# A change to a kernel

A Trainium2 kernel in Tile. Each change is traced through the code before it is run; then its result is given, and at the end why.

## The reference

~~~python
import numpy as np
import jax
import jax.numpy as jnp
def _softmax(x, axis=-1):
    return jax.nn.softmax(x, axis=axis)
def _gelu(x):
    return jax.nn.gelu(x, approximate=True)
def _silu(x):
    return jax.nn.silu(x)
def _sigmoid(x):
    return jax.nn.sigmoid(x)
def _layernorm(x, axis=-1, eps=1e-05):
    m = jnp.mean(x, axis=axis, keepdims=True)
    v = jnp.var(x, axis=axis, keepdims=True)
    return (x - m) / jnp.sqrt(v + eps)
def _scatter_add(tgt, idx, src, axis=0):
    return tgt.at[idx].add(src)
def _segment_sum(src, seg, n):
    return jax.ops.segment_sum(src, seg, n)
kernel_name = 'mk_prb_d1_jaxref_r4_046dae'
def setup_inputs(seed: int=0):
    np.random.seed(seed)
    _w = jnp.asarray
    def _L0_attn_setup():
        import jax, jax.numpy as jnp
        import numpy as np
        D_MODEL = 1024
        N_HEADS = 32
        HEAD_DIM = D_MODEL // N_HEADS
        CLIP_QKV = 8.0
        ALIBI_BIAS_MAX = 8.0
        LN_EPS = 1e-05
        def _alibi_slopes(n_heads: int, bias_max: float) -> jnp.ndarray:
            next_pow2 = 2 ** int(np.ceil(np.log2(n_heads)))
            m = np.arange(1, next_pow2 + 1, dtype=np.float32) * (bias_max / next_pow2)
            slopes = 1.0 / np.power(2.0, m)
            if next_pow2 != n_heads:
                slopes = np.concatenate([slopes[1::2], slopes[::2]])[:n_heads]
            return jnp.asarray(slopes)
        def _layer_norm(x, w, b):
            mu = jnp.mean(x, axis=-1, keepdims=True)
            var = jnp.mean(jnp.square(x - mu), axis=-1, keepdims=True)
            return (x - mu) * jax.lax.rsqrt(var + LN_EPS) * w + b
        key = jax.random.key(seed)
        ks = jax.random.split(key, 3)
        B, S = (1, 512)
        hidden_states = jax.random.normal(ks[0], (B, S, D_MODEL), dtype=jnp.float32)
        Wqkv = jax.random.normal(ks[1], (3 * D_MODEL, D_MODEL), dtype=jnp.float32) * 0.02
        Wout = jax.random.normal(ks[2], (D_MODEL, D_MODEL), dtype=jnp.float32) * 0.02
        return {'hidden_states': hidden_states, 'Wqkv': Wqkv, 'q_ln_w': jnp.ones((D_MODEL,), jnp.float32), 'q_ln_b': jnp.zeros((D_MODEL,), jnp.float32), 'k_ln_w': jnp.ones((D_MODEL,), jnp.float32), 'k_ln_b': jnp.zeros((D_MODEL,), jnp.float32), 'Wout': Wout}
    _L0_attn_in = _L0_attn_setup()
    def _L0_ffn_setup():
        import jax, jax.numpy as jnp
        import numpy as np
        def binarize_weight(W):
            alpha = jnp.mean(jnp.abs(W), axis=tuple(range(1, W.ndim)), keepdims=True)
            return alpha * jnp.sign(W)
        key = jax.random.key(seed)
        k1, k2, k3 = jax.random.split(key, 3)
        B, S, D_IN, D_OUT = (4, 512, 1024, 1024)
        x = jax.random.normal(k1, (B, S, D_IN), dtype=jnp.float32)
        weight_real = jax.random.normal(k2, (D_OUT, D_IN), dtype=jnp.float32)
        bias = jax.random.normal(k3, (D_OUT,), dtype=jnp.float32)
        return {'x': x, 'weight_real': weight_real, 'bias': bias}
    _L0_ffn_in = _L0_ffn_setup()
    _d = {'L0_attn_hidden_states': _L0_attn_in['hidden_states'], 'L0_attn_Wqkv': _L0_attn_in['Wqkv'], 'L0_attn_q_ln_w': _L0_attn_in['q_ln_w'], 'L0_attn_q_ln_b': _L0_attn_in['q_ln_b'], 'L0_attn_k_ln_w': _L0_attn_in['k_ln_w'], 'L0_attn_k_ln_b': _L0_attn_in['k_ln_b'], 'L0_attn_Wout': _L0_attn_in['Wout'], 'L0_ffn_weight_real': _L0_ffn_in['weight_real'], 'L0_ffn_bias': _L0_ffn_in['bias']}
    _x0 = _d['L0_attn_hidden_states']
    _d['L0_attn_hidden_states'] = jax.random.normal(jax.random.fold_in(jax.random.key(seed), 1), (2, 1024, 1024), dtype=_x0.dtype)
    del _x0
    return _d
def reference(L0_attn_hidden_states, L0_attn_Wqkv, L0_attn_q_ln_w, L0_attn_q_ln_b, L0_attn_k_ln_w, L0_attn_k_ln_b, L0_attn_Wout, L0_ffn_weight_real, L0_ffn_bias):
    def _L0_attn_ref(hidden_states, Wqkv, q_ln_w, q_ln_b, k_ln_w, k_ln_b, Wout):
        import jax, jax.numpy as jnp
        import numpy as np
        D_MODEL = 1024
        N_HEADS = 32
        HEAD_DIM = D_MODEL // N_HEADS
        CLIP_QKV = 8.0
        ALIBI_BIAS_MAX = 8.0
        LN_EPS = 1e-05
        def _alibi_slopes(n_heads: int, bias_max: float) -> jnp.ndarray:
            next_pow2 = 2 ** int(np.ceil(np.log2(n_heads)))
            m = np.arange(1, next_pow2 + 1, dtype=np.float32) * (bias_max / next_pow2)
            slopes = 1.0 / np.power(2.0, m)
            if next_pow2 != n_heads:
                slopes = np.concatenate([slopes[1::2], slopes[::2]])[:n_heads]
            return jnp.asarray(slopes)
        def _layer_norm(x, w, b):
            mu = jnp.mean(x, axis=-1, keepdims=True)
            var = jnp.mean(jnp.square(x - mu), axis=-1, keepdims=True)
            return (x - mu) * jax.lax.rsqrt(var + LN_EPS) * w + b
        B, S, _ = hidden_states.shape
        qkv = jnp.einsum('bsd,ed->bse', hidden_states, Wqkv)
        qkv = jnp.clip(qkv, -CLIP_QKV, CLIP_QKV)
        q, k, v = jnp.split(qkv, [D_MODEL, 2 * D_MODEL], axis=-1)
        q = _layer_norm(q, q_ln_w, q_ln_b)
        k = _layer_norm(k, k_ln_w, k_ln_b)
        q = q.reshape(B, S, N_HEADS, HEAD_DIM)
        k = k.reshape(B, S, N_HEADS, HEAD_DIM)
        v = v.reshape(B, S, N_HEADS, HEAD_DIM)
        scale = HEAD_DIM ** (-0.5)
        scores = jnp.einsum('bqhd,bkhd->bhqk', q, k) * scale
        slopes = _alibi_slopes(N_HEADS, ALIBI_BIAS_MAX)
        pos = jnp.arange(S)
        rel = (pos[None, :] - pos[:, None]).astype(jnp.float32)
        scores = scores + slopes[None, :, None, None] * rel[None, None]
        causal = pos[None, :] <= pos[:, None]
        scores = jnp.where(causal[None, None], scores, jnp.float32(-1e+30))
        probs = jax.nn.softmax(scores, axis=-1)
        out = jnp.einsum('bhqk,bkhd->bqhd', probs, v).reshape(B, S, D_MODEL)
        return jnp.einsum('bsd,ed->bse', out, Wout)
    def _L0_ffn_ref(x, weight_real, bias):
        import jax, jax.numpy as jnp
        import numpy as np
        def binarize_weight(W):
            alpha = jnp.mean(jnp.abs(W), axis=tuple(range(1, W.ndim)), keepdims=True)
            return alpha * jnp.sign(W)
        W = binarize_weight(weight_real)
        return jnp.einsum('bsi,oi->bso', x, W) + bias
    x = L0_attn_hidden_states
    xn = _layernorm(x, axis=-1)
    x = x + _L0_attn_ref(xn, L0_attn_Wqkv, L0_attn_q_ln_w, L0_attn_q_ln_b, L0_attn_k_ln_w, L0_attn_k_ln_b, L0_attn_Wout) + _L0_ffn_ref(xn, L0_ffn_weight_real, L0_ffn_bias)
    return x
_drawn_inputs = setup_inputs
def setup_inputs(seed=0):
    import zlib
    import numpy as np
    out = dict(_drawn_inputs(seed))
    spreads = {'L0_attn_q_ln_w': (1.0, 0.6),
     'L0_attn_q_ln_b': (0.0, 0.8),
     'L0_attn_k_ln_w': (1.0, 0.6),
     'L0_attn_k_ln_b': (0.0, 0.8)}
    factors = {'L0_attn_Wqkv': 8.0, 'L0_attn_Wout': 8.0}
    for name, (base, spread) in spreads.items():
        noise = np.random.default_rng([zlib.crc32(name.encode()), seed]).standard_normal(out[name].shape)
        drawn = base * np.exp(spread * noise) if base else spread * noise
        out[name] = jnp.asarray(drawn.astype(out[name].dtype))
    for name, factor in factors.items():
        out[name] = (out[name] * factor).astype(out[name].dtype)
    return out
~~~

## The kernel

This version passes the check below.

~~~python
from contextlib import ExitStack
import concourse.bass as bass
import concourse.tile as tile
from concourse import mybir
from concourse.masks import make_identity
from concourse._compat import with_exitstack
FP = mybir.dt.float32
FR = mybir.dt.float32r
BF = mybir.dt.bfloat16
AF = mybir.ActivationFunctionType
ALU = mybir.AluOpType
AX = mybir.AxisListType
N_HEADS = 32
HEAD_DIM = 32
CLIP_QKV = 8.0
ALIBI_BIAS_MAX = 8.0
EPS = 1e-5
MASKED = -3.0e38
LOWEST = -3.4e38
@with_exitstack
def parallel_block_kernel(
    ctx: ExitStack,
    tc: tile.TileContext,
    x: bass.AP,
    wqkv_t: bass.AP,
    q_w: bass.AP,
    q_b: bass.AP,
    k_w: bass.AP,
    k_b: bass.AP,
    wout_t: bass.AP,
    wffn_t: bass.AP,
    bias: bass.AP,
    out: bass.AP,
):
    nc = tc.nc
    B, S, D = x.shape
    P = 128
    NT = S // P
    NC = D // P
    HALF = 512
    NH2 = D // HALF
    G = 4
    NQB = S // HALF
    NQ = HALF // P
    LAG = 9
    RING = 28
    AHEAD, BEHIND = 70, 24
    ONE, SHORT, TURN = 0.915, 1.03, 0.55
    BEFORE = 0.4
    PART, FOLD, SWITCH = 0.95 / 512, 0.3 / 512, 0.1
    QK_SCALE = HEAD_DIM ** (-0.5)
    slopes = [2.0 ** (-(h + 1) * ALIBI_BIAS_MAX / N_HEADS) for h in range(N_HEADS)]
    ctx.enter_context(tc.manual_schedule())
    const = ctx.enter_context(tc.tile_pool(name="const", bufs=1))
    pair_pool = ctx.enter_context(tc.tile_pool(name="pair", bufs=2))
    wpool = ctx.enter_context(tc.tile_pool(name="w", bufs=RING))
    group = ctx.enter_context(tc.tile_pool(name="group", bufs=3))
    work = ctx.enter_context(tc.tile_pool(name="work", bufs=2))
    small = ctx.enter_context(tc.tile_pool(name="small", bufs=4))
    dram = ctx.enter_context(tc.tile_pool(name="dram", bufs=2, space=bass.MemoryType.DRAM))
    ps_s = ctx.enter_context(tc.tile_pool(name="ps_s", bufs=7, space=bass.MemoryType.PSUM))
    ps_o = ctx.enter_context(tc.tile_pool(name="ps_o", bufs=1, space=bass.MemoryType.PSUM))
    nc.scalar.preload_act_table_set("natural_log_exp_and_others")
    ident = const.tile([P, P], FP, tag="ident", name="ident")
    make_identity(nc, ident)
    ident_b = const.tile([P, P], BF, tag="ident_b", name="ident_b")
    nc.vector.tensor_copy(ident_b, ident)
    ones_b = const.tile([P, P], BF, tag="ones_b", name="ones_b")
    nc.vector.memset(ones_b, 1.0)
    ones = const.tile([P, HEAD_DIM], FP, tag="ones", name="ones")
    nc.vector.memset(ones, 1.0)
    mean_w = const.tile([P, P], FP, tag="mean_w", name="mean_w")
    nc.vector.memset(mean_w, 1.0 / D)
    eps_t = const.tile([P, 1], FP, tag="eps", name="eps_t")
    nc.vector.memset(eps_t, EPS)
    NO = NT
    rel = const.tile([P, S], FP, tag="rel", name="rel")
    behind = const.tile([P, P], FP, tag="behind", name="behind")
    pos = const.tile([P, G, NQ], FP, tag="pos", name="pos")
    off = const.tile([P, NO], FP, tag="off", name="off")
    kpos = const.tile([P, N_HEADS, NO], FP, tag="kpos", name="kpos")
    inv_q = const.tile([P, NC], FP, tag="inv_q", name="inv_q")
    lnp = const.tile([P, 4, NC], FP, tag="lnp", name="lnp")
    lnq = const.tile([P, 2, NC], FP, tag="lnq", name="lnq")
    shift_b = const.tile([P, NQ, P], BF, tag="shift", name="shift_b")
    def constants():
        for j, src in enumerate((q_w, q_b, k_w, k_b)):
            nc.sync.dma_start(lnp[:, j, :], src)
        yield 0.0
        nc.gpsimd.iota(
            rel,
            pattern=[[1, S]],
            base=-(S - P),
            channel_multiplier=-1,
            allow_small_or_imprecise_dtypes=True,
        )
        nc.gpsimd.affine_select(
            out=rel,
            in_=rel,
            compare_op=ALU.is_ge,
            fill=MASKED,
            base=S - P,
            pattern=[[-1, S]],
            channel_multiplier=1,
        )
        nc.gpsimd.memset(behind, 0.0)
        nc.gpsimd.affine_select(
            out=behind,
            in_=behind,
            compare_op=ALU.is_ge,
            fill=MASKED,
            base=0,
            pattern=[[1, P]],
            channel_multiplier=-1,
        )
        nc.gpsimd.iota(
            pos,
            pattern=[[0, G], [P, NQ]],
            base=-(HALF // 2),
            channel_multiplier=1,
            allow_small_or_imprecise_dtypes=True,
        )
        nc.gpsimd.iota(
            off,
            pattern=[[P, NO]],
            base=-(NT - NT // NQB) * P - HALF // 2,
            channel_multiplier=1,
            allow_small_or_imprecise_dtypes=True,
        )
        for h in range(N_HEADS):
            if h % 2 == 0:
                yield 0.0
            nc.gpsimd.tensor_scalar(kpos[:, h, :], off, slopes[h], None, ALU.mult)
            r0 = HEAD_DIM * (h % G)
            nc.vector.memset(
                inv_q[r0 : r0 + HEAD_DIM, h // G : h // G + 1], QK_SCALE / slopes[h]
            )
        for j in range(2):
            nc.vector.tensor_tensor(lnq[:, j, :], lnp[:, j, :], inv_q, ALU.mult)
        nc.gpsimd.memset(shift_b, 0.0)
    W = {}
    NI = NC // 2
    ORDER = ("11", "21", "t2", "t3", "t4", "t1", "22")
    kept = {}
    todo = []
    room = [0]
    def half(n):
        return slice(n * HALF, (n + 1) * HALF)
    def plan_load(what, block, c, src):
        def do():
            w = wpool.tile([P, HALF], FP, tag="w", name=f"w_{what}_{block}_{c}")
            nc.sync.dma_start(w, src() if callable(src) else src)
            W[what, block, c] = w
        todo.append((1, do))
    def plan_sum(what, to, a, b, c):
        def do():
            more = W[what, b, c]
            if to == "t3":
                w = W.pop((what, b, c))
            else:
                w = wpool.tile([P, HALF], FP, tag="w", name=f"w_{what}_{to}_{c}")
            eng = nc.vector if what == "k0" and to in ("t1", "t2") else nc.gpsimd
            eng.tensor_tensor(w, W[what, a, c], more, ALU.add)
            W[what, to, c] = w
        todo.append((int(to != "t3"), do))
    def plan_store(what, to, c):
        def do():
            name = f"{what[0]}{to}{c}"
            d = dram.tile([P, HALF], FP, tag=f"w{name}", name=f"wd_{name}", bufs=1)
            nc.gpsimd.dma_start(d, W[what, to, c])
            kept[name] = d
        todo.append((0, do))
    def block_of(src, e0, block):
        r = (int(block[0]) - 1) * HALF
        return src[r : r + HALF, e0 : e0 + D][:, half(int(block[1]) - 1)]
    def plan_again(what, src, e0):
        for block in ORDER:
            for c in range(NI):
                if block[0] == "t":
                    at = lambda name=f"{what[0]}{block}{c}": kept[name]
                else:
                    at = block_of(src, e0, block)[c * P : (c + 1) * P, :]
                plan_load(what, block, c, at)
    later = []
    def plan_first(what, src, e0):
        def put(block, c):
            plan_load(what, block, c, block_of(src, e0, block)[c * P : (c + 1) * P, :])
        start = what == "k0"
        for block in ("11", "21"):
            for c in range(NI):
                put(block, c)
            while later:
                plan_store(*later.pop(0))
        if start:
            for c in range(NI):
                for block in ("12", "22"):
                    put(block, c)
        for c in range(NI + 2):
            if c < NI and not start:
                for block in ("12", "22"):
                    put(block, c)
            if 0 < c <= NI:
                plan_sum(what, "t1", "11", "12", c - 1)
                plan_sum(what, "t2", "22", "t1", c - 1)
                plan_sum(what, "t3", "22", "12", c - 1)
            if c > 1:
                for to in ("t1", "t2", "t3"):
                    later.append((what, to, c - 2))
            while later and not start:
                plan_store(*later.pop(0))
        for c in range(NI + 1):
            if c < NI:
                plan_sum(what, "t4", "21", "t2", c)
            if c > 0:
                later.append((what, "t4", c - 1))
            while later and not start:
                plan_store(*later.pop(0))
    for b in range(B):
        for what, e0 in (("k", D), ("q", 0), ("v", 2 * D)):
            (plan_first if b == 0 else plan_again)(f"{what}{b}", wqkv_t, e0)
    sg = {}
    def plan_signs(n, c):
        def do():
            w = wpool.tile([P, HALF], FP, tag="w", name=f"w_f_{n}_{c}")
            nc.sync.dma_start(w, wffn_t[c * P : (c + 1) * P, half(n)])
            W["f", n, c] = w
            sg[n, c] = wpool.tile([P, HALF], FR, tag="w", name=f"sg_{n}_{c}")
        todo.append((2, do))
    for n in range(NH2):
        for c in range(NC):
            plan_signs(n, c)
    plan_again("o", wout_t, 0)
    def load_weights(count):
        room[0] += count
        while todo and todo[0][0] <= room[0]:
            cost, do = todo.pop(0)
            room[0] -= cost
            do()
    done = set()
    sides = []
    def advance_sides():
        time = 0.0
        for s in list(sides):
            cost = next(s, None)
            if cost is None:
                sides.remove(s)
            else:
                time += cost
        return time
    def io_tile(name):
        return work.tile([P, D], FP, tag="io", name=name, bufs=5)
    def raw_tile(name):
        return work.tile([P, D], FP, tag="raw", name=name, bufs=4)
    def half_tile(name):
        return work.tile([P, HALF], FP, tag="half", name=name, bufs=2)
    def score_bank(name):
        return ps_s.tile([P, HALF], FP, tag="s", name=name)
    def fill_tile(name):
        return score_bank(name)
    def tokens(t):
        return slice(t * P, (t + 1) * P)
    kd, qd, vd, od, xd = ({} for _ in range(5))
    for b in range(B):
        for what, d in (("k", kd), ("q", qd), ("o", od)):
            d[b] = dram.tile([NC, P, S], FP, tag=f"{what}d", name=f"{what}d_{b}")
        for p in range(NT // 2):
            xd[b, p] = dram.tile([P, 8, NI, P], FP, tag=f"xd{p}", name=f"xd_{b}_{p}")
        vd[b] = dram.tile([S, D], FP, tag="vd", name=f"vd_{b}")
    A11, A12, A22, S3, S1, S2, S4 = range(7)
    A21 = S3
    FACTOR = {"11": A11, "21": A12, "t2": S2, "t3": S3, "t4": A22, "t1": S1, "22": S4}
    def pair_tile(name):
        return pair_pool.tile([P, 7, NI, P], FP, tag="pair", name=name)
    def add_up(pr, eng, c0, c1):
        def at(k):
            return pr[:, k, c0:c1, :]
        eng.tensor_tensor(at(S1), at(A21), at(A22), ALU.subtract)
        eng.tensor_tensor(at(S2), at(S1), at(A11), ALU.subtract)
        eng.tensor_tensor(at(S4), at(A12), at(S2), ALU.add)
        eng.tensor_tensor(at(S3), at(A11), at(A21), ALU.subtract)
    def seven(pr, name, what, last, take, blocks=ORDER):
        for block in blocks:
            ps = fill_tile(f"mm_{name}_{block}")
            for c in range(NI):
                nc.tensor.matmul(
                    ps,
                    pr[:, FACTOR[block], c, :],
                    W[what, block, c],
                    start=(c == 0),
                    stop=(c == NI - 1),
                )
                if last:
                    load_weights(1)
                if c < NI - 1:
                    yield ONE
            take(block, ps)
            yield ONE
    def combine(name, ra, rb, ready):
        h = {}
        def plus(dst, ps, other):
            nc.vector.tensor_tensor(dst, ps, other, ALU.add)
        def less(dst, ps, other):
            nc.vector.tensor_tensor(dst, ps, other, ALU.subtract)
        def take(block, ps):
            if block == "11":
                h["u"] = half_tile(f"u_{name}")
                nc.scalar.copy(h["u"], ps)
            elif block == "21":
                plus(ra[:, half(0)], ps, h["u"])
            elif block == "t2":
                plus(h["u"], ps, h["u"])
            elif block == "t3":
                h["u3"] = half_tile(f"u3_{name}")
                plus(h["u3"], ps, h["u"])
            elif block == "t4":
                plus(rb[:, half(0)], ps, h["u3"])
            elif block == "t1":
                less(rb[:, half(1)], ps, h.pop("u3"))
                less(h["u"], ps, h["u"])
                ready(1, rb)
            else:
                plus(ra[:, half(1)], ps, h.pop("u"))
                ready(0, ra)
        return take
    def stats_of(src, what):
        stats = small.tile([P, NH2, 6], FP, tag="stats", name=f"stats_{what}")
        for n in range(NH2):
            nc.vector.bn_stats(stats[:, n, :], src[:, half(n)])
        return stats
    def spread(src, stats, what):
        mv = small.tile([P, 2], FP, tag="mv", name=f"mv_{what}")
        nc.vector.bn_aggr(mv, stats.rearrange("p n s -> p (n s)"))
        rstd = small.tile([P, 1], FP, tag="rstd", name=f"rstd_{what}")
        nc.scalar.activation(rstd, mv[:, 1:2], AF.Ln, bias=eps_t)
        nc.scalar.activation(rstd, rstd, AF.Exp, scale=-0.5)
        yield 0.0
        mean, var = mv[:, 0:1], mv[:, 1:2]
        t = small.tile([P, 1], FP, tag="newton", name=f"newton_{what}")
        nc.vector.tensor_scalar(var, var, EPS, -0.5, ALU.add, ALU.mult)
        nc.vector.scalar_tensor_tensor(t, rstd, var, rstd, ALU.mult, ALU.mult)
        nc.vector.scalar_tensor_tensor(rstd, t, 1.5, rstd, ALU.add, ALU.mult)
        nc.vector.scalar_tensor_tensor(t, mean, -1.0, rstd, ALU.mult, ALU.mult)
        yield 0.0
        nc.scalar.activation(src, src, AF.Identity, bias=t, scale=rstd)
    def transposed(src, c0, what):
        ps = ps_s.tile([P, 4, P], FP, tag="s", name=f"tr_{what}_{c0}")
        for j in range(4):
            nc.tensor.transpose(
                ps[:, j, :], src[:, (c0 + j) * P : (c0 + j + 1) * P], ident
            )
        return ps
    pairs = {}
    xin = {}
    def load_x(b, t):
        xin[b, t] = io_tile(f"x_{b}_{t}")
        nc.sync.dma_start(xin[b, t], x[b, tokens(t), :])
    xn = {}
    def normalize_x(b, t):
        what = f"x{b}_{t}"
        xn[b, t] = xin.pop((b, t))
        yield from spread(xn[b, t], stats_of(xn[b, t], what), what)
    def turn_x(b, t):
        p = t // 2
        if t % 2 == 0:
            pairs[b, p] = pair_tile(f"xT_{b}_{p}")
        pr, d = pairs[b, p], xd[b, p]
        src = xn.pop((b, t))
        for c0, k in ((0, (A11, A21)[t % 2]), (NI, (A12, A22)[t % 2])):
            ps = transposed(src, c0, f"x{b}_{t}")
            nc.scalar.copy(pr[:, k, :, :], ps)
            yield TURN
        if t + 2 < NT:
            load_x(b, t + 2)
        if t % 2 == 0:
            nc.gpsimd.dma_start(d[:, 1:3], pr[:, A11 : A12 + 1])
        else:
            nc.gpsimd.dma_start(d[:, 0], pr[:, A21])
            add_up(pr, nc.vector if (b, p) == (0, 0) else nc.gpsimd, 0, NI)
            done.add(("x", b, p))
            yield 0.0
            nc.gpsimd.dma_start(d[:, 3:], pr[:, A22:])
    def layernorm(b, t):
        yield from normalize_x(b, t)
        for _ in range(3):
            yield 0.0
        yield from turn_x(b, t)
    def load_pair(b, p):
        pairs[b, p] = pair_tile(f"xp_{b}_{p}")
        nc.sync.dma_start(pairs[b, p], xd[b, p][:, 1:])
    def clip(rows):
        nc.vector.tensor_scalar(rows, rows, -CLIP_QKV, CLIP_QKV, ALU.max, ALU.min)
    def to_channels(what, b, t, raw, par, at, d):
        name = f"{what}{b}_{t}"
        yield from spread(raw, stats_of(raw, name), name)
        for _ in range(3):
            yield 0.0
        dst = work.tile([P, NC, P], FP, tag="io", name=f"{what}T_{b}_{t}", bufs=5)
        for c0 in range(0, NC, 4):
            tr = transposed(raw, c0, name)
            for c in range(c0, c0 + 4):
                sc, bi = par[:, at, c : c + 1], par[:, at + 1, c : c + 1]
                nc.scalar.activation(
                    dst[:, c, :], tr[:, c - c0, :], AF.Identity, bias=bi, scale=sc
                )
            yield TURN
        nc.gpsimd.dma_start(d[b][:, :, tokens(t)].rearrange("c p s -> p c s"), dst)
        if t == NT - 2:
            done.add((what, b))
    def projected(what, b, ready):
        if what == "k":
            if b == 0:
                load_x(b, 0)
                load_weights(NI)
                load_x(b, 1)
                load_weights(3 * NI)
                yield from normalize_x(b, 0)
            yield from turn_x(b, 0)
            if b == 0:
                yield from normalize_x(b, 1)
                load_weights(RING - 4 * NI)
        for p in range(NT // 2):
            more = p + 1 < NT // 2
            if what == "k" and more:
                sides.append(layernorm(b, 2 * p + 2))
            elif what != "k" and more:
                load_pair(b, p + 1)
            elif what in "kq":
                load_pair(b, 0)
            name = f"{what}{b}_{p}"
            rows = [raw_tile(f"{what}raw_{b}_{2 * p + i}") for i in range(2)]
            def clipped(i, src, p=p):
                clip(src)
                ready(2 * p + i, src)
            take = combine(name, *rows, clipped)
            pr = pairs[b, p]
            args = pr, name, f"{what}{b}", not more, take
            yield from seven(*args, ORDER[:1])
            if what == "k" and p == 0:
                yield from turn_x(b, 1)
            yield from seven(*args, ORDER[1:2])
            if what == "k" and more:
                sides.append(layernorm(b, 2 * p + 3))
            assert ("x", b, p) in done
            yield from seven(*args, ORDER[2:])
    def keys_or_queries(what, b):
        par, at, d = (lnp, 2, kd) if what == "k" else (lnq, 0, qd)
        def ready(t, rows):
            sides.append(to_channels(what, b, t, rows, par, at, d))
        return projected(what, b, ready)
    def beside():
        yield from residual()
        yield from output_weights()
    def values(b):
        if b == 0:
            sides.append(beside())
        def ready(t, rows):
            nc.gpsimd.dma_start(vd[b][tokens(t), :], rows)
            if t == NT - 3 and b + 1 < B:
                for i in range(2):
                    load_x(b + 1, i)
                    sides.append(normalize_x(b + 1, i))
            if t == NT - 2:
                done.add(("v", b))
        return projected("v", b, ready)
    every_tile = [(b, t) for b in range(B) for t in range(NT)]
    def residual():
        for b, t in every_tile:
            nc.sync.dma_start(out[b, tokens(t), :], x[b, tokens(t), :])
            yield 0.0
        for _ in range(12):
            yield 0.0
        for b, t in every_tile:
            nc.gpsimd.dma_start(
                out[b, tokens(t), :], bias.partition_broadcast(P), accum_op=ALU.add
            )
            yield 0.0
            yield 0.0
    def output_weights():
        parts = {
            "t1": ("11", "12"),
            "t2": ("22", "11", "12"),
            "t3": ("12", "22"),
            "t4": ("21", "22", "11", "12"),
        }
        full = {}
        for n in range(4):
            for to, of in parts.items():
                if n >= len(of):
                    continue
                src = block_of(wout_t, 0, of[n])
                if n == 0:
                    full[to] = dram.tile([HALF, HALF], FP, tag=f"wo{to}", name=f"wd_o{to}", bufs=1)
                    nc.gpsimd.dma_start(full[to], src)
                else:
                    nc.gpsimd.dma_start(full[to], src, accum_op=ALU.add)
                yield 0.0
            for _ in range(8):
                yield 0.0
        for to, w in full.items():
            for c in range(NI):
                kept[f"o{to}{c}"] = w[c * P : (c + 1) * P, :]
    def binary_linear():
        order = [(n, c) for n in range(NH2) for c in range(NC)]
        size = {}
        alpha = pair_tile("alpha").rearrange("p k c q -> p (k c q)")
        def magnitude(a):
            w = W.pop(("f", *order[a]))
            size[a] = raw_tile(f"absw_{a}")[:, :HALF]
            nc.scalar.activation(size[a], w, AF.Abs)
            nc.scalar.activation(sg[order[a]], w, AF.Sign)
            load_weights(1)
        for a in range(3):
            magnitude(a)
        for a, (n, c) in enumerate(order):
            if c == 0:
                ps = fill_tile(f"ps_a_{n}")
            nc.tensor.matmul(
                ps, mean_w, size.pop(a), start=(c == 0), stop=(c == NC - 1)
            )
            if a + 3 < len(order):
                magnitude(a + 3)
            if c == NC - 1:
                nc.vector.tensor_copy(alpha[:, half(n)], ps)
            yield ONE
        every = every_tile
        ready = {}
        def prepare(b, t):
            xt = work.tile([P, NC, P], FP, tag="io", name=f"xt_{b}_{t}", bufs=5)
            d = xd[b, t // 2]
            if t % 2 == 0:
                nc.sync.dma_start(xt.rearrange("p (k c) q -> p k c q", k=2), d[:, 1:3])
            else:
                nc.sync.dma_start(xt[:, :NI], d[:, 0])
                nc.sync.dma_start(xt[:, NI:], d[:, 3])
            yield 0.0
            hl = []
            for c0 in range(0, NC, NI):
                two = raw_tile(f"hl_{b}_{t}_{c0}").rearrange(
                    "p (h c q) -> p h c q", h=2, c=NI
                )
                hl.append(two)
                nc.scalar.copy(two[:, 0].bitcast(FR), xt[:, c0 : c0 + NI, :])
            yield 0.0
            for two, c0 in zip(hl, range(0, NC, NI)):
                nc.vector.tensor_tensor(
                    two[:, 1].bitcast(FR), xt[:, c0 : c0 + NI, :], two[:, 0], ALU.subtract
                )
            ready[b, t] = hl
        for _ in prepare(*every[0]):
            pass
        for a, (b, t) in enumerate(every):
            hl = ready.pop((b, t))
            last = a + 1 == len(every)
            if last:
                prefetch()
            else:
                sides.append(prepare(*every[a + 1]))
            for n in range(NH2):
                ps = fill_tile(f"mm_f{b}_{t}_{n}")
                for m in range(2 * NC):
                    c = m // 2
                    nc.tensor.matmul(
                        ps,
                        hl[c // NI][:, m % 2, c % NI, :].bitcast(FR),
                        sg[n, c],
                        start=(m == 0),
                        stop=(m == 2 * NC - 1),
                    )
                    if last and m % 2 == 1:
                        load_weights(1)
                    if m % 4 == 3 and m < 2 * NC - 1:
                        yield SHORT
                fo = half_tile(f"fo_{b}_{t}_{n}")
                nc.vector.tensor_tensor(fo, ps, alpha[:, half(n)], ALU.mult)
                nc.gpsimd.dma_start(out[b, tokens(t), half(n)], fo, accum_op=ALU.add)
                yield SHORT
    blocks = [(b, qb, g) for b in range(B) for qb in range(NQB) for g in range(NC)]
    outputs = [
        (b, qb, p) for b in range(B) for qb in range(NQB) for p in range(NQ // 2)
    ]
    next_out = [0]
    loaded = {}
    def prefetch():
        if next_out[0] == len(outputs):
            return
        b, qb, p = outputs[next_out[0]]
        final = (b, qb) == blocks[-1][:2]
        parts = NI - final
        if ("o", b, qb, NI + parts - 1) not in done:
            return
        next_out[0] += 1
        t = qb * NQ + 2 * p
        pr = pair_tile(f"ot_{b}_{t}")
        for k, c0, n, u in (
            (A11, 0, NI, t),
            (A21, 0, NI, t + 1),
            (A12, NI, parts, t),
            (A22, NI, parts, t + 1),
        ):
            nc.sync.dma_start(
                pr[:, k, :n, :], od[b][c0 : c0 + n, :, tokens(u)].rearrange("c p s -> p c s")
            )
        def sums():
            yield 0.0
            yield 0.0
            add_up(pr, nc.gpsimd, 0, parts)
        sides.append(sums())
        loaded[b, qb, p] = pr, sides[-1]
    def output():
        for e in outputs:
            b, qb, p = e
            t = qb * NQ + 2 * p
            while e not in loaded or ("o", b, qb, NC - 1) not in done:
                prefetch()
                if ("o", b, qb, NC - 1) not in done:
                    yield None
            pr, sums = loaded.pop(e)
            for _ in sums:
                pass
            if (b, qb) == blocks[-1][:2]:
                ot = st["ot", b, qb, NC - 1]
                for k, i in ((A12, 0), (A22, 1)):
                    nc.vector.tensor_copy(pr[:, k, NI - 1, :], ot[:, tokens(2 * p + i)])
                add_up(pr, nc.vector, NI - 1, NI)
            def ready(i, rows, b=b, t=t):
                nc.gpsimd.dma_start(out[b, tokens(t + i), :], rows, accum_op=ALU.add)
            rows = [raw_tile(f"or_{b}_{t + i}") for i in range(2)]
            take = combine(f"o{b}_{t}", *rows, ready)
            mine = next_out[0]
            for cost in seven(pr, f"o{b}_{t}", "o", False, take):
                if next_out[0] == mine:
                    prefetch()
                yield cost
    def pieces():
        for b in range(B):
            yield from keys_or_queries("k", b)
            yield from keys_or_queries("q", b)
            yield from values(b)
        yield from binary_linear()
        yield from output()
    left = {"pieces": pieces(), "time": 0.0, "odd": False}
    def fill(time):
        left["time"] += time
        while left["time"] > 0.0:
            cost = next(left["pieces"], None)
            if cost is None:
                left["time"] = 0.0
                break
            left["odd"] = not left["odd"]
            left["time"] -= cost + (0.0 if left["odd"] else advance_sides())
    def fill_until(what):
        while what not in done:
            left["time"] = 0.0
            fill(0.01)
    st = {}
    def load_keys(b, qb, g):
        q = group.tile([P, HALF], FP, tag="q", name=f"qg_{b}_{qb}_{g}", bufs=5)
        nc.sync.dma_start(q, qd[b][g][:, half(qb)])
        k = []
        for n in range(qb + 1):
            k.append(group.tile([P, HALF], FP, tag="k", name=f"kg_{b}_{qb}_{g}_{n}", bufs=6))
            nc.sync.dma_start(k[n], kd[b][g][:, half(n)])
        st["q", b, qb, g], st["k", b, qb, g] = q, k
    def load_values(b, qb, g):
        v = []
        for n in range(qb + 1):
            v.append(
                group.tile([P, NQ, P], FP, tag="v", name=f"vg_{b}_{qb}_{g}_{n}", bufs=4)
            )
            nc.sync.dma_start(
                v[n],
                vd[b][half(n), g * P : (g + 1) * P].rearrange("(t p) d -> p t d", p=P),
            )
        st["v", b, qb, g] = v
    def open_block(*block):
        st[("mx",) + block] = small.tile(
            [P, G, NQ], FP, tag="mx", name="mx_{}_{}_{}".format(*block), bufs=3
        )
    def first_units(qb):
        units = []
        for i in range(qb * NQ, (qb + 1) * NQ):
            for k0 in range(0, (i + 1) * P, HALF):
                units.append([(i, k0, min(HALF, (i + 1) * P - k0))])
        return paired(units, lambda r: r[2])
    def second_units(qb):
        return paired(
            [[(kt, max(kt * P - qb * HALF, 0))] for kt in range((qb + 1) * NQ)],
            lambda r: HALF - r[1],
        )
    def paired(units, size):
        full = [u for u in units if size(u[0]) == HALF]
        rest = sorted((u for u in units if size(u[0]) < HALF), key=lambda u: -size(u[0]))
        out = []
        while rest:
            u = rest.pop(0)
            for w in rest:
                if size(u[0]) + size(w[0]) == HALF:
                    rest.remove(w)
                    u = u + w
                    break
            out.append(u)
        return full + out
    def first_scores(b, qb, g, unit):
        q = st["q", b, qb, g]
        name = "s1_{}_{}_{}_{}".format(b, g, *unit[0][:2])
        banks = [score_bank(f"{name}_{j}") for j in range(G)]
        c0 = 0
        for i, k0, n in unit:
            k = st["k", b, qb, g][k0 // HALF]
            for j in range(G):
                r = slice(32 * j, 32 * j + 32)
                nc.tensor.matmul(
                    banks[j][:, c0 : c0 + n],
                    q[r, tokens(i - qb * NQ)],
                    k[r, :n],
                    start=True,
                    stop=True,
                )
            c0 += n
        for j in range(G):
            c0 = 0
            for i, k0, n in unit:
                at = i - qb * NQ
                o0 = S - (i + 1) * P + k0
                m = st["mx", b, qb, g][:, j, at : at + 1]
                sums = work.tile(
                    [P, HALF], FP, tag="sums", name=f"sums{name}_{j}_{c0}", bufs=1
                )
                nc.vector.tensor_tensor_reduce(
                    out=sums[:, :n],
                    in0=banks[j][:, c0 : c0 + n],
                    in1=rel[:, o0 : o0 + n],
                    scale=1.0,
                    scalar=LOWEST if k0 == 0 else m,
                    op0=ALU.add,
                    op1=ALU.max,
                    accum_out=m,
                )
                c0 += n
    def shifts(b, qb, g):
        mx = st.pop(("mx", b, qb, g))
        sh = small.tile([P, G, NQ], FP, tag="sh", name=f"sh_{b}_{qb}_{g}", bufs=2)
        nc.gpsimd.tensor_tensor(sh, mx, pos, ALU.add)
        nc.gpsimd.tensor_scalar(sh, sh, -1.0, None, ALU.mult)
        sb = shift_b.rearrange("p i (j r) -> p j i r", j=G)
        for n in range(3):
            nc.gpsimd.tensor_copy(sb[:, :, :, n], sh)
            if n < 2:
                nc.gpsimd.tensor_tensor(sh, sh, sb[:, :, :, n], ALU.subtract)
        yield True
        ps = ps_s.tile([P, NQ, P], BF, tag="s", name=f"trs_{b}_{qb}_{g}")
        for i in range(NQ):
            nc.tensor.transpose(ps[:, i, :], shift_b[:, i, :], ident_b)
        rows = small.tile([P, HALF], BF, tag="rows", name=f"rows_{b}_{qb}_{g}", bufs=4)
        nc.scalar.copy(rows, ps.rearrange("p i q -> p (i q)"))
        st["rows", b, qb, g] = rows
    def second_scores(b, qb, g, unit):
        q, rows = st["q", b, qb, g], st["rows", b, qb, g]
        name = f"{b}_{g}_{qb}_{unit[0][0]}"
        banks = [score_bank(f"s2_{name}_{j}") for j in range(G)]
        c0 = 0
        for kt, q0 in unit:
            k = st["k", b, qb, g][kt // NQ]
            c1 = c0 + HALF - q0
            for j in range(G):
                r = slice(32 * j, 32 * j + 32)
                nc.tensor.matmul(
                    banks[j][:, c0:c1],
                    k[r, tokens(kt % NQ)],
                    q[r, q0:],
                    start=(c0 == 0),
                    stop=False,
                )
            c0 = c1
        c0 = 0
        for kt, q0 in unit:
            c1 = c0 + HALF - q0
            for j in range(G):
                r = slice(32 * j, 32 * j + 3)
                nc.tensor.matmul(
                    banks[j][:, c0:c1],
                    ones_b[r, :],
                    rows[r, q0:],
                    start=False,
                    stop=(c1 == HALF or (kt, q0) == unit[-1]),
                )
            c0 = c1
        for j in range(G):
            c0 = 0
            for kt, q0 in unit:
                if kt >= qb * NQ:
                    at = banks[j][:, c0 : c0 + P]
                    nc.vector.tensor_tensor(at, at, behind, ALU.add)
                c0 += HALF - q0
        for j in range(G):
            h = g * G + j
            pT = work.tile([P, HALF], FP, tag="pT", name=f"pT_{name}_{j}", bufs=16)
            c0 = 0
            for kt, q0 in unit:
                c1 = c0 + HALF - q0
                a = kt - qb * NQ + NT - NQ
                nc.scalar.activation(
                    pT[:, c0:c1],
                    banks[j][:, c0:c1],
                    AF.Exp,
                    bias=kpos[:, h, a : a + 1],
                    scale=slopes[h],
                )
                c0 = c1
            st["pT", name, j] = pT
            if unit[0][0] == 0:
                st["sum", b, qb, g, j] = pT
                continue
            c0 = 0
            for kt, q0 in unit:
                c1 = c0 + HALF - q0
                part_sum = st["sum", b, qb, g, j][:, q0:]
                late = (b, qb, g) == blocks[-1] and kt > NT // 2
                eng = nc.vector if late else nc.gpsimd
                eng.tensor_tensor(part_sum, part_sum, pT[:, c0:c1], ALU.add)
                c0 = c1
    def weigh_values(b, qb, g, unit, last):
        name = f"{b}_{g}_{qb}_{unit[0][0]}"
        opening = unit[0][0] == 0
        if opening:
            st["o"] = ps_o.tile([P, HALF], FP, tag="o", name=f"o_{b}_{g}_{qb}")
        po = st["o"]
        c0 = 0
        for kt, q0 in unit:
            v = st["v", b, qb, g][kt // NQ]
            c1 = c0 + HALF - q0
            for j in range(G):
                nc.tensor.matmul(
                    po[32 * j : 32 * j + 32, q0:],
                    v[:, kt % NQ, 32 * j : 32 * j + 32],
                    st["pT", name, j][:, c0:c1],
                    start=opening,
                    stop=last and (kt, q0) == unit[-1],
                )
            c0 = c1
        for j in range(G):
            del st["pT", name, j]
        if last:
            ot = work.tile([P, HALF], FP, tag="ot", name=f"o_{b}_{g}_{qb}")
            nc.scalar.copy(ot, st.pop("o"))
            st["ot", b, qb, g] = ot
    def divide(b, qb, g):
        ps = score_bank(f"den_{b}_{g}_{qb}")
        for j in range(G):
            nc.tensor.matmul(
                ps[32 * j : 32 * j + 32, :],
                ones,
                st.pop(("sum", b, qb, g, j)),
                start=True,
                stop=True,
            )
        inv = work.tile([P, HALF], FP, tag="inv", name=f"inv_{b}_{g}_{qb}", bufs=1)
        nc.scalar.activation(inv, ps, AF.Ln)
        nc.scalar.activation(inv, inv, AF.Exp, scale=-1.0)
        ot = st["ot", b, qb, g]
        if (b, qb, g) == blocks[-1]:
            nc.vector.tensor_tensor(ot, ot, inv, ALU.mult)
        else:
            nc.gpsimd.tensor_tensor(ot, ot, inv, ALU.mult)
            nc.gpsimd.dma_start(od[b][g][:, half(qb)], ot)
        done.add(("o", b, qb, g))
    first, second, opens, closes, weighs, ends = [], [], {}, {}, {}, {}
    for b, qb, g in blocks:
        opens[len(first)] = b, qb, g
        weighs[len(second) + LAG] = b, qb, g
        first += [(b, qb, g, unit) for unit in first_units(qb)]
        second += [(b, qb, g, unit) for unit in second_units(qb)]
        ends[len(second) - 1] = b, qb, g
        closes[len(first)] = b, qb, g
    steps = len(first) + LAG + 1
    def time_of(n):
        time = 0.0
        if n < len(first):
            time += sum(r[2] for r in first[n][3]) * PART + SWITCH
        for m, part_ in ((n - LAG, PART + FOLD), (n - LAG - 1, PART)):
            if 0 <= m < len(second):
                time += sum(HALF - r[1] for r in second[m][3]) * part_ + SWITCH
        return time
    middle = len(first) // B + LAG
    proj = NT // 2 * len(ORDER) * NI * ONE
    shares = []
    for n0, n1, fills in (
        (0, middle, 3 * proj + AHEAD * ONE + 6 * NT * TURN),
        (middle, steps, 1.5 * proj + 2 * NC * ONE + B * NT * 8 * SHORT - BEHIND * ONE),
    ):
        shares.append((fills + sum(time_of(n) for n in range(n0, n1))) / (n1 - n0))
    sides.append(constants())
    fill_until(("q", 0))
    load_keys(*blocks[0])
    fill(proj - AHEAD * ONE)
    chains = []
    for n in range(steps + 1):
        if n + 3 in opens:
            block = opens[n + 3]
            fill_until(("q", block[0]))
            load_keys(*block)
        if n + 2 in weighs:
            block = weighs[n + 2]
            fill_until(("v", block[0]))
            load_values(*block)
        if n in opens:
            open_block(*opens[n])
        if n < len(first):
            first_scores(*first[n])
        m = n - LAG
        if m - 2 in ends:
            divide(*ends[m - 2])
        free = max(shares[n >= middle] - time_of(n), 0.0)
        fill(free * BEFORE)
        if 0 <= m - 1 < len(second):
            weigh_values(*second[m - 1], m - 1 in ends)
        if 0 <= m < len(second):
            second_scores(*second[m])
        for c in chains:
            next(c, None)
        chains = []
        if n in closes:
            chains.append(shifts(*closes[n]))
            next(chains[-1])
        fill(free * (1.0 - BEFORE))
    fill(float("inf"))
_OUT = ((2, 1024, 1024), "float32")
def kernel(**inputs):
    import numpy as _np
    import concourse.bacc as _bacc
    import concourse.tile as _tile
    from concourse import mybir as _mybir
    from concourse.bass_utils import run_bass_kernel_spmd as _run
    def given(name):
        return _np.asarray(inputs[name])
    def columns(name):
        return _np.ascontiguousarray(given(name).reshape(-1, 128).T)
    def transposed(name):
        return _np.ascontiguousarray(given(name).T)
    laid = {
        "x": _np.ascontiguousarray(given("L0_attn_hidden_states")),
        "wqkv_t": transposed("L0_attn_Wqkv"),
        "q_w": columns("L0_attn_q_ln_w"),
        "q_b": columns("L0_attn_q_ln_b"),
        "k_w": columns("L0_attn_k_ln_w"),
        "k_b": columns("L0_attn_k_ln_b"),
        "wout_t": transposed("L0_attn_Wout"),
        "wffn_t": transposed("L0_ffn_weight_real"),
        "bias": _np.ascontiguousarray(given("L0_ffn_bias")),
    }
    nc = _bacc.Bacc("TRN2", target_bir_lowering=False, num_devices=1)
    arrays, args = {}, []
    for name, a in laid.items():
        arrays[f"in_{name}_dram"] = a
        args.append(
            nc.dram_tensor(
                f"in_{name}_dram", a.shape, _mybir.dt.from_np(a.dtype), kind="ExternalInput"
            ).ap()
        )
    shape, dtype = _OUT
    args.append(
        nc.dram_tensor(
            "out_dram", shape, _mybir.dt.from_np(_np.dtype(dtype)), kind="ExternalOutput"
        ).ap()
    )
    with _tile.TileContext(nc) as tc:
        parallel_block_kernel(tc, *args)
    r = _run(nc, [arrays], core_ids=[0])
    return r.results[0]["out_dram"]
~~~

## The check

Each version is built for the chip and then run in the instruction-level simulator with its race detector on. The run must end, and the outputs must be finite and agree with the reference within bounds. A version can fail by a data race, a semaphore race, a deadlock, NaN or inf, wrong values, a read of memory that it has not written, or a refusal by the build. The simulator fills memory that was never written with NaN and refuses most reads of bytes that still belong to an earlier tile. Tile gives a tile its slot at its first write; tiles of one tag take their slots in the order in which the code first writes them, while other ready work may be reordered; a deadlock over slots is found when the kernel is built. The race detector takes semaphore waits and drains, with what follows from them, as order. Queue order serves between TensorE's matmuls and transposes, except in the row-tile case below; on another engine it does not order a compute instruction's write after an earlier compute instruction's read, whatever the distance. It also counts as data races, when nothing orders them, two engines on one PSUM bank and 32-partition quadrant, reads included; two matmuls from different row tiles of one tiling mode into one bank and quadrant; and two Pool instructions in which different Q7 cores both read or both write the same 16 partitions, the cores being counted from each operand's start partition. A wait on an engine's compute instruction covers its earlier compute instructions. Most reads of SBUF or PSUM bytes last written under another tensor's name are refused, padding included.

## Change 1, to the kernel above

~~~diff
--- before.py
+++ after.py
@@ -159,10 +159,13 @@
                 w = W.pop((what, b, c))
             else:
                 w = wpool.tile([P, HALF], FP, tag="w", name=f"w_{what}_{to}_{c}")
-            eng = nc.vector if what == "k0" and to in ("t1", "t2") else nc.gpsimd
+            eng = nc.vector if what == "k0" else nc.gpsimd
             eng.tensor_tensor(w, W[what, a, c], more, ALU.add)
             W[what, to, c] = w
-        todo.append((int(to != "t3"), do))
+        cost = int((to, c) != ("t4", 0)) if what == "k0" else 1
+        if to == "t3":
+            cost = int((what, c) == ("k0", 0))
+        todo.append((cost, do))
     def plan_store(what, to, c):
         def do():
             name = f"{what[0]}{to}{c}"
@@ -202,12 +205,16 @@
             if 0 < c <= NI:
                 plan_sum(what, "t1", "11", "12", c - 1)
                 plan_sum(what, "t2", "22", "t1", c - 1)
-                plan_sum(what, "t3", "22", "12", c - 1)
+                if not start:
+                    plan_sum(what, "t3", "22", "12", c - 1)
             if c > 1:
                 for to in ("t1", "t2", "t3"):
                     later.append((what, to, c - 2))
             while later and not start:
                 plan_store(*later.pop(0))
+        if start:
+            for c in range(NI):
+                plan_sum(what, "t3", "22", "12", c)
         for c in range(NI + 1):
             if c < NI:
                 plan_sum(what, "t4", "21", "t2", c)
@@ -417,10 +424,10 @@
             yield from turn_x(b, 0)
             if b == 0:
                 yield from normalize_x(b, 1)
-                load_weights(RING - 4 * NI)
+                load_weights(2 * NI)
         for p in range(NT // 2):
             more = p + 1 < NT // 2
-            if what == "k" and more:
+            if what == "k" and more and p > 0:
                 sides.append(layernorm(b, 2 * p + 2))
             elif what != "k" and more:
                 load_pair(b, p + 1)
@@ -437,6 +444,11 @@
             yield from seven(*args, ORDER[:1])
             if what == "k" and p == 0:
                 yield from turn_x(b, 1)
+                if b == 0:
+                    load_weights(NI)
+                else:
+                    sides.append(output_weights())
+                sides.append(layernorm(b, 2))
             yield from seven(*args, ORDER[1:2])
             if what == "k" and more:
                 sides.append(layernorm(b, 2 * p + 3))
@@ -447,12 +459,9 @@
         def ready(t, rows):
             sides.append(to_channels(what, b, t, rows, par, at, d))
         return projected(what, b, ready)
-    def beside():
-        yield from residual()
-        yield from output_weights()
     def values(b):
-        if b == 0:
-            sides.append(beside())
+        if b > 0:
+            sides.append(residual())
         def ready(t, rows):
             nc.gpsimd.dma_start(vd[b][tokens(t), :], rows)
             if t == NT - 3 and b + 1 < B:
@@ -466,15 +475,8 @@
     def residual():
         for b, t in every_tile:
             nc.sync.dma_start(out[b, tokens(t), :], x[b, tokens(t), :])
-            yield 0.0
-        for _ in range(12):
-            yield 0.0
-        for b, t in every_tile:
-            nc.gpsimd.dma_start(
-                out[b, tokens(t), :], bias.partition_broadcast(P), accum_op=ALU.add
-            )
-            yield 0.0
-            yield 0.0
+            for _ in range(4):
+                yield 0.0
     def output_weights():
         parts = {
             "t1": ("11", "12"),
@@ -502,7 +504,9 @@
     def binary_linear():
         order = [(n, c) for n in range(NH2) for c in range(NC)]
         size = {}
-        alpha = pair_tile("alpha").rearrange("p k c q -> p (k c q)")
+        ab = pair_tile("alpha_bias").rearrange("p k c q -> p (k c q)")
+        alpha, bias_bc = ab[:, :D], ab[:, D : 2 * D]
+        nc.sync.dma_start(bias_bc, bias.partition_broadcast(P))
         def magnitude(a):
             w = W.pop(("f", *order[a]))
             size[a] = raw_tile(f"absw_{a}")[:, :HALF]
@@ -546,6 +550,7 @@
                     two[:, 1].bitcast(FR), xt[:, c0 : c0 + NI, :], two[:, 0], ALU.subtract
                 )
             ready[b, t] = hl
+            nc.gpsimd.dma_start(out[b, tokens(t), :], bias_bc, accum_op=ALU.add)
         for _ in prepare(*every[0]):
             pass
         for a, (b, t) in enumerate(every):
@@ -907,6 +912,9 @@
             open_block(*opens[n])
         if n < len(first):
             first_scores(*first[n])
+        closing = shifts(*closes[n]) if n in closes else None
+        if closing:
+            next(closing)
         m = n - LAG
         if m - 2 in ends:
             divide(*ends[m - 2])
@@ -918,10 +926,7 @@
             second_scores(*second[m])
         for c in chains:
             next(c, None)
-        chains = []
-        if n in closes:
-            chains.append(shifts(*closes[n]))
-            next(chains[-1])
+        chains = [closing] if closing else []
         fill(free * (1.0 - BEFORE))
     fill(float("inf"))
 _OUT = ((2, 1024, 1024), "float32")
~~~

### Trace

1. Hunks in order.
- H1 `plan_sum`: every `k0` sum goes to `nc.vector`; room costs change (k0 `t3` c=0 costs 1, k0 `t4` c=0 costs 0). Tag `w`, 28 slots.
- H2 `plan_first`: for `k0` the in-place `t3` sums move after all `t1`, `t2`.
- H3 `projected`: `load_weights(2 * NI)` instead of 12; `layernorm(b, 2p+2)` at the loop head only for p>0.
- H4: after `turn_x(b, 1)`, either `load_weights(NI)` or `output_weights()` as a side; then `layernorm(b, 2)`. Tags `io`, `pair`, dict `kept`.
- H5: `beside` removed; `residual()` starts in `values(1)`.
- H6: bias accumulate and 12 idle yields leave `residual`; four yields per copy to `out`.
- H7: `alpha_bias` pair tile, `bias_bc` loaded by a sync DMA.
- H8: `prepare` accumulates `bias_bc` into `out` on gpsimd.
- H9, H10: the first half of `shifts` moves before `divide`; tile `shift_b`, tags `mx`, `sh`.

2. Room count for `k0` (NI=4). The list: 16 loads; t1_0, t2_0, ..., t1_3, t2_3 (8); t3_0 (1), t3_1..3 (0); t4_0 (0), t4_1..3 (1 each). Room 4+12 covers the loads, 8 covers t1 and t2, and t3_0 blocks at room 0. The later `load_weights(NI)` pays t3_0, t4_1, t4_2, t4_3. Total 28, real tiles 16+8+4 = 28 = RING. The next entry, `q0` block 11, costs 1 and stays. Blocks 11 and 21 are loaded before their products; t3 and t4 exist before `ORDER[2:]`. `W.pop((what, "12", c))` follows every t1 that reads block 12. The ring holds.

3. `elif` chain under H3. For `what == "k"`, p=0, `more` true: the first branch fails on `p > 0`, the second on `what != "k"`, and `elif what in "kq": load_pair(b, 0)` is taken. Previously k reached this branch only at p=3. `load_pair` does:
`pairs[b, p] = pair_tile(f"xp_{b}_{p}")`
`nc.sync.dma_start(pairs[b, p], xd[b, p][:, 1:])`
The line `pr = pairs[b, p]` comes after it, so `pr` is the new tile `xp_0_0`, not `xT_0_0`.

4. Who has written `xd[0, 0][:, 1:]` by then? Only `turn_x(0, 0)` has run, ending in `nc.gpsimd.dma_start(d[:, 1:3], pr[:, A11 : A12 + 1])`. That fills planes 1 and 2 of 8. Planes 3 to 7 are written by `nc.gpsimd.dma_start(d[:, 3:], pr[:, A22:])` in `turn_x(0, 1)`, which is traced later. Tile orders that write after this read, so the load takes five never-written DRAM planes, 5 × 4 × 128 fp32 per partition, into `xp_0_0[:, 2:7]`. This happens on every schedule.

5. Are those planes used before being overwritten? The load waits on the `d[:, 1:3]` store, so planes 0 and 1 (A11, A12) are valid. Block 11 uses A11, block 21 uses `FACTOR` A12: both correct. `turn_x(0, 1)` takes `pairs[b, p]`, now `xp_0_0`: the copies write A21 (3) and A22 (2). `add_up` writes S1 (4) from 3 and 2, S2 (5) from 4 and 0, S4 (6) from 1 and 5, then S3 (3). Every unwritten plane is replaced before a compute engine reads it, and `d[:, 0]`, `d[:, 3:]` are stored from valid data. No NaN reaches a product or `out`. What remains is the DMA's read of unwritten DRAM, which the check names as a failure by itself. Whether the simulator refuses it or only copies NaN is not shown by the printed lines.

6. Same path for b=1. `xd_1_0` is another tile of the `dram` pool, also unwritten in planes 3 to 7. The same read recurs later.

7. Slots of tag `pair` (2) with the extra tile. Order: `xT_0_0`, `xp_0_0`, `xT_0_1`. `xT_0_0` is last read by the store of planes 1:3, so it is free before `xT_0_1` is written in `layernorm(0, 2)`. `xT_0_2` needs `xp_0_0` released after the p=0 products; it is appended at the head of p=1, after them. For b=1: `xT_1_0` is written while `xp_0_3` of v is finished, then `xp_1_0` takes the slot of `xp_0_3`, whose readers are all earlier. No cycle.

8. Timing of `layernorm(b, 2)` and `(b, 3)`. `xin[b, 2]` is loaded in `turn_x(b, 0)`, `xin[b, 3]` in `turn_x(b, 1)`. Sides advance every second piece. `layernorm(b, 2)` now starts four pieces (two advances) before `(b, 3)`; equal lengths up to the pair allocation keep t=2 creating `pairs[b, 1]` first. `layernorm(b, 3)` needs 2+3+2 yields, then one more advance for `done.add`: 8 advances, then the `d[:, 3:]` store on the ninth. `ORDER[2:]` has 20 pieces, 10 advances, as before. The assert at p=1 holds. t=2 finishes on advance 8 of 12.

9. `output_weights` in k1 p=0. It has 11 DMA yields plus 32 idle, 44 advances, 88 pieces; k1 has over 112. `kept["ot.."]` is read lazily by the `o` loads, released only in `binary_linear`'s last tile. It is set long before. The accumulates into `full[to]` are ordered by Tile on the DRAM tile.

10. `residual` in `values(1)`: 16 copies × 4 yields = 64 advances; copy i issues at advance 4i+1, the last at 61. v1 has 4 × 28 = 112 pieces, 56 advances, so copies 0 to 13 are traced within it. The 16 magnitude pieces give 8 more, reaching 64, so copies 14 and 15 precede `prepare(*every[0])`. Each plain copy is traced before any accumulate on its rows. The bias accumulate for (b, t) sits in `prepare`, traced before that tile's `fo` accumulates; two accumulating DMAs on one range need a completion wait, as the Trainium skill, "DMA: Bandwidth & Descriptors", states. The lines carry no explicit wait and rely on Tile's dependency tracking of `out`.

11. `ab` has 7 × 4 × 128 = 3584 columns; `alpha` 0:1024, `bias_bc` 1024:2048, disjoint. The broadcast is a source repeat with equal dtypes on sync, the accumulate is on gpsimd: both legal. The tile holds one `pair` slot until the last multiply; `prefetch` takes the other. Every bias accumulate is traced before the last tile.

12. `shifts` moved. At step n in `closes`, `mx` of the closed block was completed at n-1. The previous block's transposes of `shift_b` ran at least four steps earlier. The transposes still run at n+1 through `chains`, and the block's `second_scores` starts LAG=9 after its opening, with 4 to 8 first units per block, unchanged. At n = len(first) the last close occurs inside `range(steps + 1)`. `mx` has 3 slots, unaffected.

13. Vector sums for `k0`: both inputs are SBUF fp32 from partition 0, legal. In-place t3 after t1 on the same engine is a tile dependency that Tile covers.

14. Weighing. The one fault found is step 4: the unintended `load_pair(0, 0)` reads planes 3 to 7 of `xd_0_0` before any write, certain on every schedule and early in the kernel. Step 5 shows the values stay right, so NaN or wrong output is not expected; a pass is possible if a DMA copy of unwritten DRAM is tolerated. The ordering of accumulates on `out` is a lesser and later risk. The forecast is a refusal for reading unwritten memory.

Verdict before the run: it reads memory that it has not written, or goes out of bounds (chance of passing: 42 in 100).

### Result

The version produced NaN or inf.

~~~text
NonfiniteError: xd_0_0_111 has 327680 nan elements, 71.42857142857143%
~~~

## Trying a fix

Steps 3 and 4 already found this: `load_pair(0, 0)` runs at p=0. The message's `xd_0_0_111` is that source: 5 unwritten planes × 4 × 128 × 128 partitions are 327680 NaN elements, 5/7 or 71.43% of the read. The `elif` must exclude every p but the last.

~~~diff
--- before.py
+++ after.py
@@ -432,5 +432,5 @@
             elif what != "k" and more:
                 load_pair(b, p + 1)
-            elif what in "kq":
+            elif what in "kq" and not more:
                 load_pair(b, 0)
             name = f"{what}{b}_{p}"
~~~

At p=0 of k no branch is taken, so `pairs[b, 0]` stays `xT_0_0` or `xT_1_0`; k and q still reload pair 0 at p=3, after all its planes were stored. The repair adds no tile and removes one per batch. The ring of 28, the moved layernorm, the shifts and 64 advances for 16 residual copies appear consistent. The remaining risk is in the later part that this run never reached, chiefly the bias accumulates into `out`. Chance of passing: 85 in 100.

The patched version passed the check.

The pass confirms that the early load was the fault, and the later accumulates into `out` drew no objection; the patched version was not run on a chip. The patch cures the fault by removing the load, adds no order and gives up nothing. "Must exclude every p but the last" is too strong: excluding p=0 is enough, since k at p=1 and p=2 takes the first branch. The moved `shifts` was not tested alone.

## Why change 1 failed

The rule comes from the check and the message: unwritten memory holds NaN, and a DMA source containing NaN is rejected although no compute engine reads those values.

In the original kernel, k reached `elif what in "kq"` only at p=3, long after all of the pair's planes had been stored.

By the code only the checker objects: `turn_x(0, 1)` overwrites the five never-written planes of the copy before any engine reads them (not run on a chip).

The trace in hindsight. Steps 3 and 4 decided it. The result settles step 5's doubt: the simulator stops, reporting NaN in the DMA's source. Step 14 did not expect NaN; the run was reported as NaN, though in that source and not in an output.

Step 9, "released only in `binary_linear`'s last tile", is false: the 16 `load_weights(1)` calls in `magnitude` pay the last two sign entries (4) and 12 `o` loads, the four `t2` loads among them.

Step 12, "4 to 8 first units", is false: pairing gives 3 (qb=0) or 7 (qb=1). "At least four steps earlier" is false: the minimum is two.

Steps 10 and 13 rested on Tile's unprinted dependency tracking. The accumulates on `out`, step 14's lesser risk, stand unchanged in the patched version, which passes the simulator.

To carry over. When a term is added to a condition in an `if`/`elif` chain, run the newly excluded case through the remaining branches. If it lands on a read of a tile, list which parts have been written by then, even where the copy is overwritten before use.
